# A change to a kernel

A Trainium2 kernel in raw Bass. Each change is traced through the code before it is run; then its result is given, and at the end why.

## The inputs

From the reference program:

~~~python
kernel_name = 'mk_seq_postln_d2_jaxref_r8_e1a34d'
~~~

The reference program's inputs, by name, type and shape:

~~~text
L0_attn_x: float32 [2, 512, 256]
L0_attn_Wq: float32 [256, 256]
L0_attn_Wk: float32 [256, 256]
L0_attn_Wv: float32 [256, 256]
L0_attn_Wo: float32 [256, 256]
L0_ffn_SU_ug: float32 [256]
L0_ffn_SU_dp: float32 [1024]
L0_ffn_Wscale_ug: float32 [2048]
L0_ffn_Wscale_dp: float32 [256]
L0_ffn_W_up: float32 [1024, 256]
L0_ffn_W_gate: float32 [1024, 256]
L0_ffn_W_down: float32 [256, 1024]
L1_attn_w_qkv: float32 [3072, 256]
L1_attn_w_out: float32 [256, 2048]
L1_attn_q_norm_w: float32 [64]
L1_attn_k_norm_w: float32 [64]
L1_ffn_w_gate: float32 [1024, 256]
L1_ffn_w_up: float32 [1024, 256]
L1_ffn_w_down: float32 [256, 1024]
~~~

## The kernel

This version passes the check below. Parts that the changes do not touch are left out, as marked.

~~~python
from contextlib import ExitStack
import numpy as np
import concourse.bass as bass
from concourse import mybir
ALU = mybir.AluOpType
ACT = mybir.ActivationFunctionType
AX = mybir.AxisListType
F32 = mybir.dt.float32
F32R = mybir.dt.float32r
BF16 = mybir.dt.bfloat16
P = 128
B, T, C = 2, 512, 256
KB = C // P
TT = T // P
LN_EPS = 1e-5
H0, HD0 = 16, 16
HG = 4
NHG = H0 // HG
ATTN_THRESHOLD, ATTN_EPS = -0.1, 1e-6
W0_AT = [0, 512, 896, 1152]
W0_COLS = 1280
PART_BLOCKS = [[0], [1], [2, 3]]
PART_AT = [(W0_AT[kbs[0]], sum(T - kb * P for kb in kbs)) for kbs in PART_BLOCKS]
INTER = 1024
NI = INTER // P
KV, REP, HD1 = 8, 4, 64
WIN = 64
NQ = T // WIN
GW = (REP + 1) * HD1
GV = GW + HD1
GN = GW + HD1
RMS_EPS = 1e-6
MASKED = -1e30
NIT = B * KV
TENSOR_PASS = [("turn1q", 4, 0), ("turn1k", 4), ("out1", 6, 0), ("proj1", 1, 1), ("turn_p", 5, 0), ("turn_p", 5, 2),
    ("proj1", 1, 0), ("turn_p", 5, 1), ("scores1", 4, 0), ("proj1", 1, 2), ("pv1", 5, 0), ("proj1", 1, 3), ("scores1",
    4, 1), ("turn_p", 5, 3), ("out1", 6, 1), ("pv1", 5, 1), ("turn1q", 3, 1)]
SCALAR_PASS = [("squares", 2), ("turn1q", 4, 1), ("turn1q", 4, 0), ("proj1", 1, 1), ("turn1k", 4), ("turn_p", 5, 0),
    ("proj1", 1, 0), ("turn_p", 5, 1), ("turn_p", 5, 2), ("exps", 4, 0), ("pv1", 5, 0), ("exps", 4, 1), ("proj1", 1,
    2), ("proj1", 1, 3), ("wout", 5), ("turn_p", 5, 3), ("exps", 4, 2), ("pv1", 5, 1), ("exps", 4, 3)]
VECTOR_PASS = [("values1", 2), ("probs", 5, 3), ("rope_sums", 3), ("maxima", 4, 0), ("maxima", 4, 1), ("square_sums",
    2), ("normed", 3), ("maxima", 4, 2), ("maxima", 4, 3), ("pv1", 5, 0), ("probs", 4, 0), ("probs", 4, 1),
    ("cosines", 2), ("pv1", 5, 1), ("probs", 4, 2)]
GPSIMD_PASS = [("rms_inverses", 3), ("sines", 2), ("wout", 5)]
PASSES = NIT + max(step[1] for step in TENSOR_PASS + SCALAR_PASS + VECTOR_PASS + GPSIMD_PASS)
OUT_BEHIND = max(step[1] for step in TENSOR_PASS if step[0] == "out1")
EARLY_AT = [NI + 5, NI + 6, NI + 7]
EARLY = len(EARLY_AT)
SLOTS = 3
FLAG = 2
RING = 6
FFN1_CHUNKS = [("ug1", c) for c in range(4)] + [("down1", c) for c in range(2)]
WOUT_FIRST = NIT + 1 - next(step[1] for step in SCALAR_PASS if step[0] == "wout")
CHUNKS = ([("x", 0, "split", "dve"), ("w0", 0, "split", "dve"), ("w0", 1, "split", "dve"), ("x", 1, "split", "dve"),
# ... lines 55 to 61 left out
LOADS = [k for k, ch in enumerate(CHUNKS) if ch[2] != "tree"]
CHUNK_NO = {(name, c): k for k, (name, c, _, _) in enumerate(CHUNKS)}
CHUNK_COLS = {"x": 1024, "w0": 1024, "had": P, "down0": 1024, "ug0": 1024, "msk": 1024, "eye": P,
              "qkv": KB * GV, "wout": 512, "ug1": 1024, "down1": 1024}
def counted(k, wanted):
    return sum(1 for ch in CHUNKS[:k + 1] if wanted(ch))
def has(i):
    return 0 <= i < NIT
TENSOR_FIRST = [("qk0", 0, 1), ("v0", 0), ("qk0", 0, 0), ("scores0", 0, 0, 0), ("scores0", 0, 0, 1),
# ... lines 71 to 82 left out
SCALAR_FIRST = [("chunk", ("x", 0)), ("chunk", ("w0", 0)), ("chunk", ("w0", 1)), ("qk0", 0, 1), ("v0", 0),
# ... lines 84 to 94 left out
VECTOR_FIRST = [("chunk", ("x", 0)), ("chunk", ("w0", 0)), ("chunk", ("w0", 1)), ("qk0", 0, 1), ("scales",),
# ... lines 96 to 106 left out
GPSIMD_FIRST = [("tree",), ("scores0", 0, 0, 0), ("scores0", 0, 0, 1), ("scores0", 0, 0, 2), ("scores0", 0, 1, 0),
# ... lines 108 to 149 left out
LATER = later_steps()
def post_ln_two_layers(nc, dram, out):
    with ExitStack() as ctx:
        def sem(name):
            return ctx.enter_context(nc.semaphore(name))
        def place(scope, name, shape, dt=F32):
            return scope.enter_context(nc.sbuf_tensor(name, [P] + shape, dt))
        def keep(name, shape, dt=F32):
            return place(ctx, name, shape, dt)
# ... lines 159 to 170 left out
        bias0 = keep("bias_threshold", [1])
        parity = keep("head_parity", [2])
        half = keep("minus_half", [REP * (REP + 1)])
        stats = keep("ln_stats", [TT, 6])
        mv = keep("ln_mean_var", [TT, 2])
        var_eps = keep("ln_var_eps", [TT])
        rstd = keep("ln_rstd", [TT])
        rs0 = keep("row_sums0", [TT, HG])
        ri0 = keep("row_inverse0", [TT, HG])
        with ExitStack() as s:
            ug0h = place(s, "ug0_high", [4, 1024], F32R)
# ... lines 182 to 190 left out
            wol = place(s, "wout_low", [2, 2, C], F32R)
            qt1 = place(s, "q_t", [2, NQ, 2, WIN], F32)
            kt1 = place(s, "k_t", [2, T], F32)
            pr = place(s, "probs", [4, 4, P], F32)
            end_b = nc.sbuf_base
        hold_a = keep("place_a", [(max(end_a, end_b) - nc.sbuf_base + 3) // 4])
        with ExitStack() as s:
            wt = place(s, "weights_t", [2, HG, W0_COLS], F32)
            dtmp = place(s, "down_scaled", [2, 512], F32)
            pair = place(s, "ug0_sum_difference", [1024], F32)
            end_a = nc.sbuf_base
        with ExitStack() as s:
            qkvh = place(s, "qkv_high", [KV, KB * GV], F32R)
            qkvl = place(s, "qkv_low", [KV, KB * GV], F32R)
            end_b = nc.sbuf_base
        with ExitStack() as s:
            ug1h = place(s, "ug1_high", [4, 1024], F32R)
            ug1l = place(s, "ug1_low", [4, 1024], F32R)
            dn1h = place(s, "down1_high", [2, 1024], F32R)
            dn1l = place(s, "down1_low", [2, 1024], F32R)
            end_c = nc.sbuf_base
        hold_b = keep("place_b", [(max(end_a, end_b, end_c) - nc.sbuf_base + 3) // 4])
        base_c = nc.sbuf_base
        with ExitStack() as s:
            w0h = place(s, "w0_high", [2, KB, 512], F32R)
            w0l = place(s, "w0_low", [2, KB, 512], F32R)
            w0_end = nc.sbuf_base
            q0 = place(s, "q0_t", [KB, T], F32)
            k0 = place(s, "k0_t", [KB, 2, T], F32)
            vaug = place(s, "v0_and_ones", [TT, H0, 32], F32)
            osb = place(s, "out0_t", [T], F32)
            an = place(s, "out0_rows", [TT, C], F32)
            ath = place(s, "out0_t_high", [KB, T], F32R)
            atl = place(s, "out0_t_low", [KB, T], F32R)
            ph = place(s, "prep_high", [1024], F32R)
            pl = place(s, "prep_low", [1024], F32R)
        with ExitStack() as s:
            v1 = place(s, "v1_rows", [5, 2, TT, HD1], F32)
            rot1 = place(s, "rope_cos_part", [TT, GW], F32)
            ssq = place(s, "square_sums", [TT * (REP + 1)], F32)
            rr = place(s, "rms_inverse", [2, TT * (REP + 1)], F32)
            negm = place(s, "minus_max", [4, 4], F32)
            psum1 = place(s, "prob_sums", [4, 4], F32)
            pinv = place(s, "prob_inverse", [4, 4], F32)
            place(s, "until_w0_ends", [(w0_end - nc.sbuf_base) // 4])
            ffn0_at = nc.sbuf_base
            prt = place(s, "probs_t", [4, 512], F32)
            ah = place(s, "out1_t_high", [2, T], F32R)
            al = place(s, "out1_t_low", [2, T], F32R)
            woh = place(s, "wout_high", [2, 2, C], F32R)
            ffn1_at = nc.sbuf_base
            qraw = place(s, "qkv_rows", [2, TT, GV], F32)
            rot2 = place(s, "rope_sin_part", [TT, GW], F32)
            sq = place(s, "squares", [TT, GW], F32)
            cos5 = place(s, "cos_weighted", [TT, GW], F32)
            sin5 = place(s, "sin_weighted", [TT, GW], F32)
# ... lines 247 to 250 left out
        ffn_buffers = []
        for layer, at in ((0, ffn0_at), (1, ffn1_at)):
            with ExitStack() as s:
                place(s, f"below_ffn{layer}", [(at - base_c) // 4])
                ffn_buffers.append((place(s, f"silu_gate{layer}", [2, T], F32), place(s, f"hidden{layer}", [2, T], F32),
                                    place(s, f"hidden_high{layer}", [3, T], F32R),
                                    place(s, f"hidden_low{layer}", [3, T], F32R)))
        ps = ctx.enter_context(nc.psum_tensor("psum", [P, 8, 512], F32))
# ... lines 259 to 280 left out
        hi_done = sem("high_of_bank")
# ... lines 282 to 296 left out
        def chunk_wait(eng, key):
            k = CHUNK_NO[key]
            kind, low = CHUNKS[k][2:]
            if kind != "copy":
                eng.wait_ge(ch_hi, counted(k, lambda c: c[2] != "copy"))
            eng.wait_ge(ch_lo[low], counted(k, lambda c: c[3] == low))
        def emptied(eng, *keys):
            for key in keys:
                bank, n = job[key]
                eng.wait_ge(emptied_[bank], n + 1)
        after_out = {}
        unmarked = []
        hi_no = {}
        block = ctx.enter_context(nc.Block())
        @block.tensor
        def _(pe):
            def claim(key, bank=None):
                if bank is None:
                    bank = ring_at[0] % RING
                    ring_at[0] += 1
                job[key] = (bank, fills[bank])
                if fills[bank]:
                    pe.wait_ge(emptied_[bank], fills[bank])
                fills[bank] += 1
                for out in unmarked:
                    after_out[out] = key
                unmarked.clear()
                return ps[:, bank, :], full[bank]
            def three(o, a, b_, first, last, **kw):
                (ah_, al_), (bh_, bl_) = a, b_
                nc.tensor.matmul(o, ah_, bh_, start=first, stop=False, **kw)
                nc.tensor.matmul(o, ah_, bl_, start=False, stop=False, **kw)
                return nc.tensor.matmul(o, al_, bh_, start=False, stop=last, **kw)
            acc = {}
            def x_ready(layer, b):
                if layer == 0:
                    chunk_wait(pe, ("x", b))
                else:
                    emptied(pe, *[("xt", layer, b, kb) for kb in range(KB)])
            def qk0(b, m):
                x_ready(0, b)
                chunk_wait(pe, ("w0", 0))
                for z in (1, 0):
                    o, done = claim(("qk0", b, z, m))
                    for kb in range(KB):
                        at = z * C + m * P
                        mm = three(o, (w0h[:, 0, kb, at:at + P], w0l[:, 0, kb, at:at + P]),
                                   (xh[:, b, kb, :], xl[:, b, kb, :]), kb == 0, kb == KB - 1)
                    mm.then_inc(done, 1)
            def v0(b):
                chunk_wait(pe, ("w0", 1))
                for half_ in range(2):
                    o, done = claim(("v0", b, half_))
                    for t2 in range(2):
                        t = 2 * half_ + t2
                        for kb in range(KB):
                            mm = three(o[:, t2 * C:(t2 + 1) * C],
                                       (xh[:, b, kb, t * P:(t + 1) * P], xl[:, b, kb, t * P:(t + 1) * P]),
                                       (w0h[:, 1, kb, 0:C], w0l[:, 1, kb, 0:C]), kb == 0, kb == KB - 1)
                    mm.then_inc(done, 1)
            def scores0(b, hg, part):
                m, odd = divmod(hg, 2)
                if part == 0:
                    emptied(pe, ("qk0", b, 0, m), ("qk0", b, 1, m))
                heads = [claim(("scores0", b, hg, part, h4)) for h4 in range(HG)]
                at = 0
                for kb in PART_BLOCKS[part]:
                    w = T - kb * P
                    keys = slice(kb * P, (kb + 1) * P)
                    for h4 in range(HG):
                        r = slice(32 * h4, 32 * h4 + 32)
                        mm = nc.tensor.matmul(heads[h4][0][:, at:at + w], k0[r, m, odd, keys], q0[r, m, kb * P:T],
                                              start=True, stop=True)
                        if kb == PART_BLOCKS[part][-1]:
                            mm.then_inc(heads[h4][1], 1)
                    at += w
            def pv0(b, hg, half_):
                n = b * NHG + hg
                if half_ == 0:
                    acc["pv0"] = claim(("pv0", b, hg), 6)
                    emptied(pe, ("v0", b, 0), ("v0", b, 1))
                    pe.wait_ge(vaug_set, 1)
                o, done = acc["pv0"]
                for kb in (2 * half_, 2 * half_ + 1):
                    pe.wait_ge(w_mask, TT * n + kb + 1)
                    for h4 in range(HG):
                        w = T - kb * P
                        mm = nc.tensor.matmul(o[32 * h4:32 * h4 + 32, kb * P:T], vaug[:, kb, 8 * (hg // 2) + 2 * h4 + hg % 2, :],
                                              wt[:, hg % 2, h4, W0_AT[kb]:W0_AT[kb] + w],
                                              start=kb == 0, stop=kb == TT - 1, skip_group_check=True)
                if half_:
                    mm.then_inc(done, 1)
            def turn0(b, hg):
                emptied(pe, ("pv0", b, hg))
                pe.wait_ge(const_in["identity"], 16)
                o, done = claim(("turn0", b, hg), 7)
                for t in range(TT):
                    mm = nc.tensor.transpose(o[:, t * P:(t + 1) * P], osb[:, t * P:(t + 1) * P], ident[:])
                mm.then_inc(done, 1)
            def at0(b):
                emptied(pe, *[("turn0", b, hg) for hg in range(NHG)])
                for kb in range(KB):
                    o, done = claim(("at0", b, kb))
                    for t in range(TT):
                        mm = nc.tensor.transpose(o[:, t * P:(t + 1) * P], an[:, t, kb * P:(kb + 1) * P], ident[:])
                    mm.then_inc(done, 1)
            def wo0(b):
                emptied(pe, *[("at0", b, kb) for kb in range(KB)])
                for half_ in range(2):
                    o, done = claim(("y", 0, b, half_))
                    for t2 in range(2):
                        t = 2 * half_ + t2
                        for kb in range(KB):
                            mm = three(o[:, t2 * C:(t2 + 1) * C],
                                       (ath[:, kb, t * P:(t + 1) * P], atl[:, kb, t * P:(t + 1) * P]),
                                       (w0h[:, 1, kb, C:2 * C], w0l[:, 1, kb, C:2 * C]), kb == 0, kb == KB - 1)
                    mm.then_inc(done, 1)
            def xt(layer, b):
                pe.wait_ge(xn_done, (layer - 1) * B + b + 1)
                for kb in range(KB):
                    o, done = claim(("xt", layer, b, kb))
                    for t in range(TT):
                        mm = nc.tensor.transpose(o[:, t * P:(t + 1) * P], xn[:, b * TT + t, kb * P:(kb + 1) * P],
                                                 ident[:])
                    mm.then_inc(done, 1)
            def prep_ug(c):
                chunk_wait(pe, ("ug0", c))
                for m in range(KB):
                    o, done = claim(("prep_ug", c, m))
                    nc.tensor.matmul(o, had[:], ph[:, m * 512:(m + 1) * 512], start=True, stop=False)
                    nc.tensor.matmul(o, had[:], pl[:, m * 512:(m + 1) * 512], start=False, stop=True).then_inc(done, 1)
            def prep_down(c):
                chunk_wait(pe, ("had", 0))
                chunk_wait(pe, ("down0", c))
                for m in range(2):
                    o, done = claim(("prep_down", c, m))
                    nc.tensor.matmul(o, had[:], ph[:, m * 512:(m + 1) * 512], start=True, stop=False)
                    nc.tensor.matmul(o, had[:], pl[:, m * 512:(m + 1) * 512], start=False,
                                     stop=True).then_inc(done, 1)
            def ffn(layer, n):
                sg, hf, hh, hl = ffn_buffers[layer]
# ... lines 438 to 473 left out
            def proj1(k, t):
                b, g = divmod(k, KV)
                if t == 0:
                    if g == 0:
                        x_ready(2, b)
                    chunk_wait(pe, ("qkv", g))
                o, done = claim(("proj1", k, t))
                for kb in range(KB):
                    mm = three(o[:, 0:GV], (xh[:, b, kb, t * P:(t + 1) * P], xl[:, b, kb, t * P:(t + 1) * P]),
                               (qkvh[:, g, kb * GV:(kb + 1) * GV], qkvl[:, g, kb * GV:(kb + 1) * GV]),
                               kb == 0, kb == KB - 1)
                mm.then_inc(done, 1)
            def turn1k(k):
                pe.wait_ge(qn_done, k + 1)
                o, done = claim(("turn1k", k))
                for t in range(TT):
                    mm = nc.tensor.transpose(o[:, t * P:(t + 1) * P], qn[:, t, REP * HD1:GN], ident[:])
                mm.then_inc(done, 1)
            def turn1q(k, hp):
                pe.wait_ge(qn_done, k + 1)
                o, done = claim(("turn1q", k, hp))
                for t in range(TT):
                    mm = nc.tensor.transpose(o[:, t * P:(t + 1) * P], qn[:, t, hp * P:(hp + 1) * P], ident[:])
                mm.then_inc(done, 1)
# ... lines 498 to 517 left out
            def turn_p(k, c):
                pe.wait_ge(pr_done[c], k + 1)
                o, done = claim(("turn1p", k, c))
                for q in range(4):
                    mm = nc.tensor.transpose(o[:, q * P:(q + 1) * P], pr[:, c, q, :], ident[:])
                mm.then_inc(done, 1)
            def pv1(k, half_):
                if half_ == 0:
                    pe.wait_ge(v1_done, k + 1)
                o, done = claim(("pv1", k, half_))
                emptied(pe, ("turn1p", k, 2 * half_), ("turn1p", k, 2 * half_ + 1))
                for q4 in range(4):
                    for h2 in range(2):
                        cols = slice(q4 * P, (q4 + 1) * P)
                        mm = nc.tensor.matmul(o[64 * h2:64 * h2 + 64, cols],
                                              v1[:, k % 5, 1 - q4 % 2, 2 * half_ + q4 // 2, :],
                                              prt[:, 2 * half_ + h2, cols], start=True, stop=True)
                mm.then_inc(done, 1)
# ... lines 536 to 556 left out
            def attn1(k):
                for step, behind, *part in TENSOR_PASS:
                    if has(k - behind):
                        in_pass[step](k - behind, *part)
            do = dict(qk0=qk0, v0=v0, scores0=scores0, pv0=pv0, turn0=turn0, at0=at0, wo0=wo0, xt=xt,
                      prep_ug=prep_ug, prep_down=prep_down, ffn=ffn, attn1=attn1)
            for step, *args in TENSOR_FIRST + LATER:
                if step in do:
                    do[step](*args)
        def take(eng, key):
            bank, n = job[key]
            eng.wait_ge(full[bank], n + 1)
            return ps[:, bank, :], emptied_[bank]
        def filled(eng, key):
            bank, n = job[key]
            eng.wait_ge(full[bank], n + 1)
        def rows_free(eng, k):
            if k >= 2:
                for read in (ss_done, cos_done, sin_done, v1_done):
                    eng.wait_ge(read, k - 1)
        def raw_chunk(eng, k):
            n = LOADS.index(k)
            eng.wait_ge(ch_in[n % SLOTS], 16 * (n // SLOTS + 1))
            return raw[:, n % SLOTS, 0:CHUNK_COLS[CHUNKS[k][0]]]
        def chunk_target(name, c):
            if name == "x":
                return [a[:, c].rearrange("p k t -> p (k t)") for a in (xh, xl)]
            if name == "w0":
                return [a[:, c].rearrange("p k t -> p (k t)") for a in (w0h, w0l)]
            if name in ("ug0", "down0"):
                return [ph[:], pl[:]]
            if name == "wout":
                return [a[:, c % 2].rearrange("p k t -> p (k t)") for a in (woh, wol)]
            return [a[:, c, :] for a in {"qkv": (qkvh, qkvl), "ug1": (ug1h, ug1l), "down1": (dn1h, dn1l)}[name]]
        @block.sync
        def _(sp):
            def load_chunk(n):
                k = LOADS[n]
                name, c = CHUNKS[k][:2]
                if n >= SLOTS:
                    chunk_wait(sp, CHUNKS[LOADS[n - SLOTS]][:2])
                sp.dma_start(raw[:, n % SLOTS, 0:CHUNK_COLS[name]],
                             dram[name][:, c % KV if name == "wout" else c, :]).then_inc(ch_in[n % SLOTS], 16)
            def load_const(tile, name):
                sp.dma_start(tile[:], dram[name]).then_inc(const_in[name], 16)
# ... lines 602 to 611 left out
            for b in range(B):
                rows = slice(b * TT, (b + 1) * TT)
                sp.dma_start(xn[:, rows, :], dram["x_rows"][:, rows, :]).then_inc(rows_in[b], 16)
            for n in range(SLOTS + 2, len(LOADS)):
                if CHUNKS[LOADS[n]][0] == "msk":
                    filled(sp, ("y", 0, B - 1, 1))
# ... lines 618 to 624 left out
        @block.scalar
        def _(act):
            def high(key, dst, **scale):
                o, _ = take(act, key)
                hi_no[key] = len(hi_no) + 1
                if scale:
                    nc.scalar.activation(dst, o, ACT.Copy, **scale).then_inc(hi_done, 1)
                else:
                    nc.scalar.copy(dst, o).then_inc(hi_done, 1)
            def chunk(key):
                k = CHUNK_NO[key]
                name, c, kind, low = CHUNKS[k]
                if kind == "copy":
                    return
                if kind == "split":
                    src = raw_chunk(act, k)
                elif kind == "pair":
                    act.wait_ge(pair_done, c + 1)
                    src = pair[:]
                else:
                    act.wait_ge(tree_done, 1)
                    src = tree[:, 1, 4 * c:4 * c + 4, :].rearrange("p a b -> p (a b)")
                nc.scalar.copy(chunk_target(name, c)[0], src).then_inc(ch_hi, 1)
            def qk0(b, m):
                act.wait_ge(const_in["parity"], 16)
                if b:
                    filled(act, ("scores0", b - 1, 2 * m + 1, 2, HG - 1))
                o, _ = take(act, ("qk0", b, 1, m))
                hi_no["qk0", b, 1, m] = len(hi_no) + 1
                nc.scalar.activation(k0[:, m, 0, :], o, ACT.Copy, scale=parity[:, 0:1]).then_inc(hi_done, 1)
                o, done = take(act, ("qk0", b, 0, m))
                nc.scalar.activation(q0[:, m, :], o, ACT.Copy, scale=float(HD0) ** -0.5).then_inc(done, 1)
            def v0(b):
                act.wait_ge(vaug_zero, 1)
                for half_ in range(2):
                    o, done = take(act, ("v0", b, half_))
                    nc.scalar.copy(vaug[:, 2 * half_:2 * half_ + 2, :, 0:HD0],
                                   o.rearrange("p (t h d) -> p t h d", t=2, h=H0)).then_inc(done, 1)
            def scores0(b, hg, part):
                act.wait_ge(bias_set, 1)
                at, w = PART_AT[part]
                for h4 in (0, 2):
                    o, done = take(act, ("scores0", b, hg, part, h4))
                    nc.scalar.activation(wt[:, hg % 2, h4, at:at + w], o[:, 0:w], ACT.Relu,
                                         bias=bias0[:]).then_inc(done, 1)
            def pv0(b, hg, half_):
                if half_ == 0:
                    return
                o, done = take(act, ("pv0", b, hg))
                n = b * NHG + hg
                if n:
                    filled(act, ("turn0",) + divmod(n - 1, NHG))
                nc.scalar.copy(osb[:], o).then_inc(done, 1)
            def at0(b):
                for kb in range(KB):
                    high(("at0", b, kb), ath[:, kb, :])
            def xt(layer, b):
                for kb in range(KB):
                    high(("xt", layer, b, kb), xh[:, b, kb, :])
            def prep_ug(c):
                act.wait_ge(const_in["sign_ug"], 16)
                for m in range(KB):
                    high(("prep_ug", c, m), ug0h[:, c, m * 512:(m + 1) * 512], scale=sign_ug[:, m:m + 1])
            def prep_down(c):
                for m in range(2):
                    emptied(act, ("prep_down", c, m))
                    nc.scalar.copy(dn0h[:, c, m * 512:(m + 1) * 512], dtmp[:, m, :]).then_inc(dn_hi, 1)
            def ffn(layer, n):
# ... lines 693 to 695 left out
                i = n % NI
                o, done = take(act, ("ffn", layer, n, 1))
                if n >= 2:
                    emptied(act, ("ffn", layer, n - 2, 0))
# ... lines 700 to 705 left out
            def proj1(k, t):
                rows_free(act, k)
                o, done = take(act, ("proj1", k, t))
                nc.scalar.copy(qraw[:, k % 2, t, :], o[:, 0:GV]).then_inc(done, 1)
            def squares(k):
                for t in range(TT):
                    emptied(act, ("proj1", k, t))
                if k:
                    act.wait_ge(ss_done, k)
                nc.scalar.activation(sq[:], qraw[:, k % 2, :, 0:GW], ACT.Square).then_inc(sq_done, 1)
            def turn1k(k):
                o, done = take(act, ("turn1k", k))
                nc.scalar.copy(kt1[:, k % 2, :], o).then_inc(done, 1)
            def turn1q(k, hp):
                o, done = take(act, ("turn1q", k, hp))
                nc.scalar.copy(qt1[:, k % 2, :, hp, :], o.rearrange("p (qb w) -> p qb w", qb=NQ)).then_inc(done, 1)
            def exps(k, c):
                o, done = take(act, ("scores1", k, c))
                act.wait_ge(mx_done[c], k + 1)
                if k:
                    filled(act, ("turn1p", k - 1, c))
                for q in range(4):
                    e = nc.scalar.activation(pr[:, c, q, :], o[:, q * P:(q + 1) * P], ACT.Exp,
                                             bias=negm[:, c, q:q + 1], accum_out=psum1[:, c, q:q + 1])
                e.then_inc(done, 1)
            def turn_p(k, c):
                o, done = take(act, ("turn1p", k, c))
                if k:
                    filled(act, ("pv1", k - 1, c // 2))
                nc.scalar.copy(prt[:, c, :], o).then_inc(done, 1)
            def pv1(k, half_):
                o, _ = take(act, ("pv1", k, half_))
                hi_no[("pv1", k, half_)] = len(hi_no) + 1
                nc.scalar.copy(ah[:, :, half_ * 256:(half_ + 1) * 256].rearrange("p hp (q w) -> p q hp w", q=4),
                               o.rearrange("p (q hp w) -> p q hp w", q=4, hp=2)).then_inc(hi_done, 1)
            def wout(k):
                if k >= 2:
                    for half_ in range(2):
                        filled(act, after_out[k - 2, half_])
                chunk(("wout", k))
            in_pass = dict(proj1=proj1, turn1k=turn1k, turn1q=turn1q, turn_p=turn_p, pv1=pv1, squares=squares,
                            exps=exps, wout=wout)
            def attn1(k):
                for step, behind, *part in SCALAR_PASS:
                    if has(k - behind):
                        in_pass[step](k - behind, *part)
            do = dict(chunk=chunk, qk0=qk0, v0=v0, scores0=scores0, pv0=pv0, at0=at0, xt=xt,
                      prep_ug=prep_ug, prep_down=prep_down, ffn=ffn, attn1=attn1)
            for step, *args in SCALAR_FIRST + LATER:
# ... lines 755 to 757 left out
        def _(dve):
            links = [0]
            def link(ins):
                links[0] += 1
                ins.then_inc(vlink, 1)
                dve.wait_ge(vlink, links[0])
            def low(key, dst, hi, o=None):
                o_, done = take(dve, key)
                dve.wait_ge(hi_done, hi_no[key])
                nc.vector.tensor_tensor(dst, o_ if o is None else o(o_), hi.bitcast(F32), ALU.subtract).then_inc(
                    done, 1)
            def chunk(key):
                k = CHUNK_NO[key]
                name, c, kind, lo = CHUNKS[k]
                if lo != "dve":
                    return
                if kind == "tree":
                    dve.wait_ge(tree_done, 1)
                    r = tree[:, 1, 4 * c:4 * c + 4, :].rearrange("p a b -> p (a b)")
                elif kind == "pair":
                    dve.wait_ge(pair_done, c + 1)
                    r = pair[:]
                else:
                    r = raw_chunk(dve, k)
                if kind != "copy":
                    dve.wait_ge(ch_hi, counted(k, lambda x: x[2] != "copy"))
                    hi, dst = chunk_target(name, c)
                    last = nc.vector.tensor_tensor(dst, r, hi.bitcast(F32), ALU.subtract)
                elif name == "had":
                    last = nc.vector.tensor_copy(had[:], r)
                elif name == "eye":
                    last = nc.vector.tensor_copy(eye2[:], r)
                else:
                    last = nc.vector.tensor_copy(wmask[:].rearrange("p a b -> p (a b)"), r)
                last.then_inc(ch_lo["dve"], 1)
            def qk0(b, m):
                if b:
                    filled(dve, ("scores0", b - 1, 2 * m + 1, 2, HG - 1))
                o, done = take(dve, ("qk0", b, 1, m))
                dve.wait_ge(hi_done, hi_no["qk0", b, 1, m])
                nc.vector.tensor_scalar(k0[:, m, 1, :], o, parity[:, 1:2], None, ALU.mult).then_inc(done, 1)
            def scores0(b, hg, part):
                at, w = PART_AT[part]
                for h4 in (1, 3):
                    o, done = take(dve, ("scores0", b, hg, part, h4))
                    nc.vector.tensor_scalar(wt[:, hg % 2, h4, at:at + w], o[:, 0:w], -ATTN_THRESHOLD, 0.0,
                                            ALU.add, ALU.max).then_inc(done, 1)
            def turn0(b, hg):
                o, done = take(dve, ("turn0", b, hg))
                ov = o.rearrange("p (t h w) -> p t h w", t=TT, h=HG)
                link(nc.vector.tensor_scalar(rs0[:], ov[:, :, :, HD0], ATTN_EPS, None, ALU.add))
                link(nc.vector.reciprocal(ri0[:], rs0[:]))
                nc.vector.tensor_tensor(
                    an[:].rearrange("p t (m h z d) -> p m z t h d", m=2, h=HG, z=2)[:, hg // 2, hg % 2],
                    ov[:, :, :, 0:HD0],
                    ri0[:].rearrange("p t (h a) -> p t h a", a=1).to_broadcast([P, TT, HG, HD0]),
                    ALU.mult).then_inc(done, 1)
            def at0(b):
                for kb in range(KB):
                    low(("at0", b, kb), atl[:, kb, :], ath[:, kb, :])
            def xt(layer, b):
                for kb in range(KB):
                    low(("xt", layer, b, kb), xl[:, b, kb, :], xh[:, b, kb, :])
            def ln(layer, b):
                if layer == 0:
                    dve.wait_ge(rows_in[b], 16)
                for half_ in range(2):
                    o, done = take(dve, ("y", layer, b, half_))
                    at = b * TT + 2 * half_
                    nc.vector.tensor_tensor(xn[:, at:at + 2, :], o.rearrange("p (t c) -> p t c", t=2),
                                            xn[:, at:at + 2, :], ALU.add).then_inc(done, 1)
                    emptied(dve, ("y", layer, b, half_))
                    nc.vector.bn_stats(stats[:, 2 * half_, :], xn[:, at, :])
                    link(nc.vector.bn_stats(stats[:, 2 * half_ + 1, :], xn[:, at + 1, :]))
                    for t in (2 * half_, 2 * half_ + 1):
                        last = nc.vector.bn_aggr(mv[:, t, :], stats[:, t, :])
                last.then_inc(ln_var, 1)
                dve.wait_ge(ln_var, layer * B + b + 1)
                dve.wait_ge(ln_rstd, layer * B + b + 1)
                for t in range(TT):
                    at = b * TT + t
                    last = nc.vector.tensor_scalar(xn[:, at, :], xn[:, at, :], mv[:, t, 0:1], rstd[:, t:t + 1],
                                                   ALU.subtract, ALU.mult)
                last.then_inc(xn_done, 1)
            def prep_ug(c):
                dve.wait_ge(const_in["sign_ug"], 16)
                for m in range(KB):
                    key = ("prep_ug", c, m)
                    o, done = take(dve, key)
                    dve.wait_ge(hi_done, hi_no[key])
                    cols = slice(m * 512, (m + 1) * 512)
                    nc.vector.scalar_tensor_tensor(out=ug0l[:, c, cols], in0=o, scalar=sign_ug[:, m:m + 1],
                                                   in1=ug0h[:, c, cols].bitcast(F32), op0=ALU.mult,
                                                   op1=ALU.subtract).then_inc(done, 1)
            def prep_down(c):
                dve.wait_ge(const_in["sign_dp"], 16)
                dve.wait_ge(scales_set, 1)
                for m in range(2):
# ... lines 856 to 858 left out
                    for j in range(2):
                        i = 4 * c + 2 * m + j
                        last = nc.vector.scalar_tensor_tensor(
                            out=dtmp[:, m, j * C:(j + 1) * C], in0=o[:, j * C:(j + 1) * C], scalar=sign_dp[:, i:i + 1],
                            in1=scale_dp[:], op0=ALU.mult, op1=ALU.mult)
                    last.then_inc(done, 1)
            def ffn(layer, n):
                sg, hf, hh, hl = ffn_buffers[layer]
# ... lines 867 to 872 left out
                nc.vector.scalar_tensor_tensor(out=hf[:, n % 2, :], in0=o, scalar=sc, in1=sg[:, n % 2, :],
                                               op0=ALU.mult, op1=ALU.mult).then_inc(done, 1)
                dve.wait_ge(hh_done, nn + 1)
                nc.vector.tensor_tensor(hl[:, n % 3, :], hf[:, n % 2, :], hh[:, n % 3, :].bitcast(F32),
                                        ALU.subtract).then_inc(hl_done, 1)
            def rope_tables():
                dve.wait_ge(tables_in, 32)
                for z, tab in enumerate((cos5, sin5)):
                    for t in range(TT):
                        angle = ctab[:, z, t, :].rearrange("p (a d) -> p a d", a=1)
                        for h0, h1, by in ((0, REP, float(HD1) ** -0.5), (REP, REP + 1, 1.0)):
                            cols = slice(h0 * HD1, h1 * HD1)
                            last = nc.vector.scalar_tensor_tensor(
                                out=tab[:, t, cols].rearrange("p (h d) -> p h d", d=HD1),
                                in0=nw[:, z, cols].rearrange("p (h d) -> p h d", d=HD1), scalar=by,
                                in1=angle.to_broadcast([P, h1 - h0, HD1]), op0=ALU.mult, op1=ALU.mult)
                last.then_inc(tabs_done, 1)
            def values1(k):
                slot, r = k % 5, qraw[:, k % 2]
                for t in range(TT):
                    emptied(dve, ("proj1", k, t))
                if k >= 5:
                    for half_ in range(2):
                        filled(dve, ("pv1", k - 5, half_))
                if k < 5:
                    nc.vector.memset(v1[0:HD1, slot, 1, 0, :], 0.0)
                nc.vector.tensor_copy(v1[:, slot, 0, :, :], r[:, :, GW:GV])
                nc.vector.tensor_copy(v1[0:64, slot, 1, 1:TT, :], r[64:128, 0:TT - 1, GW:GV])
                nc.vector.tensor_copy(v1[64:128, slot, 1, :, :], r[0:64, :, GW:GV]).then_inc(v1_done, 1)
            def cosines(k):
                if k:
                    dve.wait_ge(qn_done, k)
                for t in range(TT):
                    emptied(dve, ("proj1", k, t))
                if k == 0:
                    dve.wait_ge(tabs_done, 1)
                nc.vector.tensor_tensor(rot1[:], qraw[:, k % 2, :, 0:GW], cos5[:], ALU.mult).then_inc(cos_done, 1)
            def square_sums(k):
                dve.wait_ge(sq_done, k + 1)
                if k:
                    dve.wait_ge(rr_done, k)
                nc.vector.tensor_reduce(ssq[:].rearrange("p (t h) -> p t h", t=TT),
                                        sq[:].rearrange("p t (h d) -> p t h d", d=HD1), AX.X, ALU.add).then_inc(
                                            ss_done, 1)
            def rope_sums(k):
                dve.wait_ge(cos_done, k + 1)
                dve.wait_ge(sin_done, k + 1)
                nc.vector.tensor_tensor(rot1[:], rot1[:], rot2[:], ALU.add).then_inc(rope_sum, 1)
            def normed(k):
# ... lines 922 to 934 left out
                nc.vector.tensor_tensor(
                    qn[:, :, 0:REP * HD1].rearrange("p t (h d) -> p t h d", d=HD1),
                    rot1[:, :, 0:REP * HD1].rearrange("p t (h d) -> p t h d", d=HD1),
                    inverse[:, :, 0:REP, :].to_broadcast([P, TT, REP, HD1]), ALU.mult).then_inc(qn_done, 1)
            def probs(k, c):
                emptied(dve, ("scores1", k, c))
                link(nc.vector.reciprocal(pinv[:, c, :], psum1[:, c, :]))
                nc.vector.tensor_tensor(pr[:, c], pr[:, c],
                                        pinv[:, c, :].rearrange("p (q a) -> p q a", a=1).to_broadcast([P, 4, P]),
                                        ALU.mult).then_inc(pr_done[c], 1)
            def maxima(k, c):
                o, done = take(dve, ("scores1", k, c))
                nc.vector.tensor_reduce(negm[:, c, :], o.rearrange("p (q w) -> p q w", q=4), AX.X, ALU.max,
                                        negate=True).then_inc(mx_done[c], 1)
            def pv1(k, half_):
                cols = slice(half_ * 256, (half_ + 1) * 256)
                low(("pv1", k, half_), al[:, :, cols].rearrange("p hp (q w) -> p q hp w", q=4),
                    ah[:, :, cols].rearrange("p hp (q w) -> p q hp w", q=4),
                    lambda o: o.rearrange("p (q hp w) -> p q hp w", q=4, hp=2))
            in_pass = dict(pv1=pv1, maxima=maxima, probs=probs, cosines=cosines,
                           square_sums=square_sums, normed=normed, values1=values1, rope_sums=rope_sums)
            def attn1(k):
                for step, behind, *part in VECTOR_PASS:
                    if has(k - behind):
                        in_pass[step](k - behind, *part)
# ... lines 960 to 963 left out
            dve.wait_ge(vaug_zero, 1)
            nc.vector.memset(vaug[:, :, :, HD0:HD0 + 1], 1.0).then_inc(vaug_set, 1)
            def tree_step():
                for name in ("scale_ug", "scale_dp"):
                    dve.wait_ge(const_in[name], 16)
                nc.vector.tensor_scalar(scale_ug[:], scale_ug[:], float(C) ** -0.5, None, ALU.mult)
                nc.vector.tensor_scalar(scale_dp[:], scale_dp[:], float(INTER) ** -0.5, None,
                                        ALU.mult).then_inc(scales_set, 1)
            do["scales"] = tree_step
            for step, *args in VECTOR_FIRST + LATER:
# ... lines 974 to 976 left out
        def _(pool):
            links = [0]
            def link(ins):
                links[0] += 1
                ins.then_inc(plink, 1)
                pool.wait_ge(plink, links[0])
            def tree_step():
                pool.wait_ge(tree_in, 16)
                for n, st in enumerate((4, 2, 1)):
                    a = tree[:, n % 2].rearrange("p (g z s) c -> p g z (s c)", z=2, s=st)
                    o = tree[:, 1 - n % 2].rearrange("p (g z s) c -> p g z (s c)", z=2, s=st)
                    nc.gpsimd.tensor_tensor(o[:, :, 0, :], a[:, :, 0, :], a[:, :, 1, :], ALU.add)
                    last = nc.gpsimd.tensor_tensor(o[:, :, 1, :], a[:, :, 0, :], a[:, :, 1, :], ALU.subtract)
                    if st > 1:
                        link(last)
                last.then_inc(tree_done, 1)
            def pair_step(c):
                if c:
                    chunk_wait(pool, ("ug0", c - 1))
                r = raw_chunk(pool, CHUNK_NO["ug0", c])
                nc.gpsimd.tensor_tensor(pair[:, 0:512], r[:, 0:512], r[:, 512:1024], ALU.add)
                nc.gpsimd.tensor_tensor(pair[:, 512:1024], r[:, 0:512], r[:, 512:1024], ALU.subtract).then_inc(
                    pair_done, 1)
            def chunk(key):
                k = CHUNK_NO[key]
                name, c, kind, lo = CHUNKS[k]
                if lo != "pool":
                    return
                hi, dst = chunk_target(name, c)
                r = raw_chunk(pool, k)
                pool.wait_ge(ch_hi, counted(k, lambda x: x[2] != "copy"))
                nc.gpsimd.tensor_tensor(dst, r, hi.bitcast(F32), ALU.subtract).then_inc(ch_lo["pool"], 1)
            def scores0(b, hg, part):
                emptied(pool, *[("scores0", b, hg, part, h4) for h4 in range(HG)])
                for kb in PART_BLOCKS[part]:
                    w = wt[:, hg % 2, :, W0_AT[kb]:W0_AT[kb] + P]
                    nc.gpsimd.affine_select(w, w, pattern=[[0, HG], [1, P]], compare_op=ALU.is_ge, fill=0.0, base=0,
                                            channel_multiplier=-1).then_inc(w_mask, 1)
            def prep_down(c):
                for m in range(2):
                    cols = slice(m * 512, (m + 1) * 512)
                    pool.wait_ge(dn_hi, 2 * c + m + 1)
                    nc.gpsimd.tensor_tensor(dn0l[:, c, cols], dtmp[:, m, :], dn0h[:, c, cols].bitcast(F32),
                                            ALU.subtract).then_inc(dn_lo, 1)
            def ln(layer, b):
                pool.wait_ge(ln_var, layer * B + b + 1)
                link(nc.gpsimd.tensor_scalar(var_eps[:], mv[:, :, 1], LN_EPS, None, ALU.add))
                nc.gpsimd.tensor_tensor(rstd[:], var_eps[:], half[:, 0:TT], ALU.pow).then_inc(ln_rstd, 1)
            def sines(k):
# ... lines 1026 to 1034 left out
                for z in range(2):
                    last = nc.gpsimd.tensor_tensor(ov[:, :, :, z, :], rv[:, :, :, 1 - z, :], sv[:, :, :, z, :], ALU.mult)
                last.then_inc(sin_done, 1)
            def rms_inverses(k):
                pool.wait_ge(ss_done, k + 1)
                if k >= 2:
                    pool.wait_ge(qn_done, k - 1)
                r = rr[:, k % 2, :]
                link(nc.gpsimd.tensor_scalar(r, ssq[:], 1.0 / HD1, RMS_EPS, ALU.mult, ALU.add))
                nc.gpsimd.tensor_tensor(r, r, half[:], ALU.pow).then_inc(rr_done, 1)
            def wout(k):
                chunk(("wout", k))
            in_pass = dict(sines=sines, rms_inverses=rms_inverses, wout=wout)
            def attn1(k):
                for step, behind, *part in GPSIMD_PASS:
                    if has(k - behind):
                        in_pass[step](k - behind, *part)
# ... lines 1052 to 1057 left out
def constants():
# ... lines 1059 to 1066 left out
    msk[:, 0] = np.tile(np.concatenate([first] + [plain] * 7, axis=1), (2, 1))
    eye = np.zeros((P, 1, P), f)
    eye[:, 0] = np.tile(np.eye(WIN, dtype=f), (2, 2))
# ... lines 1070 to 1082 left out
def kernel(L0_attn_x, L0_attn_Wq, L0_attn_Wk, L0_attn_Wv, L0_attn_Wo, L0_ffn_SU_ug, L0_ffn_SU_dp, L0_ffn_Wscale_ug,
# ... lines 1084 to 1088 left out
    def k_rows(w):
        w = a(w).T
        return w.reshape(w.shape[0] // P, P, w.shape[1]).transpose(1, 0, 2)
    def up_gate(up, gate):
        w = np.stack([k_rows(up), k_rows(gate)], axis=2)
        w = w.reshape(P, KB, 2, 4, 2, P).transpose(0, 3, 1, 4, 2, 5)
        return w.reshape(P, 4, 1024)
# ... lines 1096 to 1125 left out
    for name, v in arrays.items():
        v = np.ascontiguousarray(v)
        feed["in_" + name] = v
        dram[name] = nc.dram_tensor("in_" + name, v.shape, mybir.dt.from_np(v.dtype), kind="ExternalInput").ap()
    out = nc.dram_tensor("out", (B, T, C), F32, kind="ExternalOutput").ap()
# ... lines 1131 to 1134 left out
~~~

## The check

Each version is built for the chip and then run in the instruction-level simulator with its race detector on. The run must end, and the outputs must be finite and agree with the reference within bounds. A version can fail by a data race, a semaphore race, a deadlock, NaN or inf, wrong values, a read of memory that it has not written, or a refusal by the build. The simulator fills memory that was never written with NaN and refuses most reads of bytes that still belong to an earlier tile.

## Change 1, to the kernel above

~~~diff
--- before.py
+++ after.py
@@ -215,8 +215,10 @@
             w0h = place(s, "w0_high", [2, KB, 512], F32R)
             w0l = place(s, "w0_low", [2, KB, 512], F32R)
             w0_end = nc.sbuf_base
-            q0 = place(s, "q0_t", [KB, T], F32)
-            k0 = place(s, "k0_t", [KB, 2, T], F32)
+            q0h = place(s, "q0_t_high", [KB, T], F32R)
+            q0l = place(s, "q0_t_low", [KB, T], F32R)
+            k0h = place(s, "k0_t_high", [KB, 2, T], F32R)
+            k0l = place(s, "k0_t_low", [KB, 2, T], F32R)
             vaug = place(s, "v0_and_ones", [TT, H0, 32], F32)
             osb = place(s, "out0_t", [T], F32)
             an = place(s, "out0_rows", [TT, C], F32)
@@ -363,12 +365,13 @@
                 for kb in PART_BLOCKS[part]:
                     w = T - kb * P
                     keys = slice(kb * P, (kb + 1) * P)
-                    for h4 in range(HG):
-                        r = slice(32 * h4, 32 * h4 + 32)
-                        mm = nc.tensor.matmul(heads[h4][0][:, at:at + w], k0[r, m, odd, keys], q0[r, m, kb * P:T],
-                                              start=True, stop=True)
-                        if kb == PART_BLOCKS[part][-1]:
-                            mm.then_inc(heads[h4][1], 1)
+                    for term, (k_, q_) in enumerate(((k0h, q0h), (k0h, q0l), (k0l, q0h))):
+                        for h4 in range(HG):
+                            r = slice(32 * h4, 32 * h4 + 32)
+                            mm = nc.tensor.matmul(heads[h4][0][:, at:at + w], k_[r, m, odd, keys], q_[r, m, kb * P:T],
+                                                  start=term == 0, stop=term == 2, skip_group_check=True)
+                            if kb == PART_BLOCKS[part][-1] and term == 2:
+                                mm.then_inc(heads[h4][1], 1)
                     at += w
             def pv0(b, hg, half_):
                 n = b * NHG + hg
@@ -649,11 +652,11 @@
                 act.wait_ge(const_in["parity"], 16)
                 if b:
                     filled(act, ("scores0", b - 1, 2 * m + 1, 2, HG - 1))
-                o, _ = take(act, ("qk0", b, 1, m))
-                hi_no["qk0", b, 1, m] = len(hi_no) + 1
-                nc.scalar.activation(k0[:, m, 0, :], o, ACT.Copy, scale=parity[:, 0:1]).then_inc(hi_done, 1)
-                o, done = take(act, ("qk0", b, 0, m))
-                nc.scalar.activation(q0[:, m, :], o, ACT.Copy, scale=float(HD0) ** -0.5).then_inc(done, 1)
+                for odd in range(2):
+                    o, _ = take(act, ("qk0", b, 1, m))
+                    hi_no["qk0", b, 1, m, odd] = len(hi_no) + 1
+                    nc.scalar.activation(k0h[:, m, odd, :], o, ACT.Copy, scale=parity[:, odd:odd + 1]).then_inc(hi_done, 1)
+                high(("qk0", b, 0, m), q0h[:, m, :], scale=float(HD0) ** -0.5)
             def v0(b):
                 act.wait_ge(vaug_zero, 1)
                 for half_ in range(2):
@@ -794,8 +797,17 @@
                 if b:
                     filled(dve, ("scores0", b - 1, 2 * m + 1, 2, HG - 1))
                 o, done = take(dve, ("qk0", b, 1, m))
-                dve.wait_ge(hi_done, hi_no["qk0", b, 1, m])
-                nc.vector.tensor_scalar(k0[:, m, 1, :], o, parity[:, 1:2], None, ALU.mult).then_inc(done, 1)
+                for odd in range(2):
+                    dve.wait_ge(hi_done, hi_no["qk0", b, 1, m, odd])
+                    last = nc.vector.scalar_tensor_tensor(out=k0l[:, m, odd, :], in0=o, scalar=parity[:, odd:odd + 1],
+                                                          in1=k0h[:, m, odd, :].bitcast(F32), op0=ALU.mult,
+                                                          op1=ALU.subtract)
+                last.then_inc(done, 1)
+                o, done = take(dve, ("qk0", b, 0, m))
+                dve.wait_ge(hi_done, hi_no["qk0", b, 0, m])
+                nc.vector.scalar_tensor_tensor(out=q0l[:, m, :], in0=o, scalar=float(HD0) ** -0.5,
+                                               in1=q0h[:, m, :].bitcast(F32), op0=ALU.mult,
+                                               op1=ALU.subtract).then_inc(done, 1)
             def scores0(b, hg, part):
                 at, w = PART_AT[part]
                 for h4 in (1, 3):
~~~

### Trace

1. The diff, hunk by hunk.
 - Allocation: `q0` and `k0` become `q0h`, `q0l`, `k0h`, `k0l` in F32R. Later names in that scope move up.
 - PE `scores0`: three terms per `kb` over four heads, into the same four claimed banks. The increment moves to `term == 2`.
 - ACT `qk0`: two scaled reads of bank `("qk0", b, 1, m)`, each incrementing `hi_done`, then `high` on `("qk0", b, 0, m)`.
 - DVE `qk0`: two residuals from the key bank, one `done`, then one residual and `done` for the query bank.

2. Space. `q0` was 2·512·4 = 4096 bytes and `k0` 8192. The four new buffers take 24576, so growth is 12288. From `base_c`, the first scope is 16384 (w0) + 24576 + 8192 (`vaug`) + 2048 (`osb`) + 4096 (`an`) + 8192 (`ath`, `atl`) + 8192 (`ph`, `pl`) = 71680. The second scope pads `v1` through `pinv` to 16384. It then adds `prt` 8192, `ah`, `al`, `woh` 12288, `qraw` 12288 and four 5120 tables, reaching 69632 before the omitted lines 247 to 250. The peak therefore grows by at most 2048 bytes, and the whole total cannot be formed from the print.

3. Overlays. Offsets from `base_c`: `q0h` 16384, `q0l` 20480, `k0h` 24576, `k0l` 32768 to 40960, `vaug` 40960, `osb` 49152, `an` 51200, `ath` 55296, `atl` 59392, `ph` 63488, `pl` 67584 to 71680. The ffn0 buffers cover 16384 to 36864, formerly `q0`, `k0` and `vaug`, now the q buffers, `k0h` and half of `k0l`.
 The old scope ended at 59392, exactly where `cos5` starts. Now `cos5` (59392 to 64512) lies over `atl` and part of `ph`, and `sin5` (64512 to 69632) over `ph` and part of `pl`. Does `rope_tables` write them before PE finishes `wo0(1)` or the prep steps? Its position is in the omitted step lists. This is a possible second fault that the print cannot decide.

4. PE operands and accumulation. Each matmul reads 32 rows of F32R SBUF starting at 0, 32, 64 or 96 and writes 128 partitions by `w` columns, at most 512 fp32, one bank. Each head has its own bank, so different row tiles do not share one. For part 0, term 0 starts each head, and terms 1 and 2 add to it. In part 2, `kb=2` fills columns 0 to 255 through all three terms, and only then does `kb=3` start at 256. Its `start` clears bits of a group that is already finished, not its data, as the Trainium skill's PSUM page says. The arithmetic is high·high + high·low + low·high, scaled by parity and by 0.25 on the proper sides.

5. PE completion signals. `mm.then_inc(heads[h4][1], 1)` runs for the last `kb` and term 2 only: one increment per head. That matches one `claim`. Matmuls complete in program order by the TensorE page, so head 3's signal also covers the earlier reads of k and q. The ACT and DVE waits for b=1, `filled(... ("scores0", 0, 2 * m + 1, 2, HG - 1))`, therefore cover all reads of half `m` before its overwrite.

6. Counting `hi_done`. For a first trip with N earlier entries, odd 0 gets N+1, odd 1 gets N+2 and the query gets N+3. Three new keys meet three increments. The five-part keys differ from the four-part query key, so none collides. The last trip (b=1, m=1) has the same form. DVE looks up exactly these names; the scalar block is traced before the vector block, so they exist.

7. Readiness of the operands. PE waits on `emptied` for both banks. DVE increments the key bank once, after odd 1, having waited for N+2. It increments the query bank once after waiting for N+3. Thus `k0h` and `q0h` are covered through DVE, and `k0l` odd 0 precedes odd 1 on a strict FIFO engine. The old ACT increment on the query bank is gone and DVE supplies its replacement, so the fill counts stay at one. No missing producer or circular wait appears here.

8. DVE operands. `scalar_tensor_tensor` takes one PSUM tensor, one SBUF tensor and a parity pointer or immediate. A VectorE instruction allows one PSUM tensor input, and the output is 4-byte SBUF. The ACT side's `const_in["parity"]` wait precedes its increments, so DVE's parity reads are ordered through `hi_done`.

9. Who reads the key bank, and when? ACT runs:
 - odd 0: `activation(k0h[:, m, 0, :], o, ...)`, increment to N+1;
 - odd 1: `activation(k0h[:, m, 1, :], o, ...)` on the same `o`, increment to N+2.
 DVE runs:
 - wait for N+1, read `o` for `k0l[:, m, 0, :]`;
 - wait for N+2, read `o` for `k0l[:, m, 1, :]`.
 Does anything separate ACT's odd 1 read from DVE's odd 0 read? ACT waits only on `full` in its second `take`, which is already met. DVE waits only for N+1, which is ACT's first read. Neither waits for the other. Both stream 512 columns over 128 partitions of one bank.

10. Are two reads harmless? The PSUM page says reads against reads are included: ScalarE and VectorE in the same bank and quadrant at once raise `PSUM_COLLISION`, and colliding readers mostly get wrong data. The removed code had one ACT read of the key bank, after which DVE waited on `hi_done`, although its `k0[:, m, 1, :]` result used nothing from ACT. That wait kept the two readers apart. The new first wait opens DVE exactly as ACT's second read becomes eligible. With b=0, m=0 or m=1 the overlap is available on the first such bank, unless DVE is running far behind. All four (b, m) trips repeat it.

11. Other shared banks. The query bank has one ACT read, incrementing to N+3, and DVE waits for N+3 before reading, so that pair is ordered. ACT reads heads 0 and 2 of `scores0` while DVE reads heads 1 and 3, in different banks.

12. Weighing. The unordered ACT and DVE reads of the `("qk0", b, 1, m)` bank come first, in the opening score work, and rest wholly on printed lines. The moved overlay of `cos5` and `sin5` is later and undecided. Accumulation, counts and values close. The forecast is a PSUM bank conflict between ACT's odd 1 read and DVE's odd 0 read, reported as a race.

Verdict before the run: it fails with a data race (chance of passing: 8 in 100).

### Result

The version failed with a data race.

~~~text
PsumBankConflict: PSUM bank conflict (core 0): DVE READ(psum) and the earlier Activation READ(psum) both use PSUM bank 0, partitions 0-31, and nothing orders them: the earlier instruction is Activation instruction #5 and engine DVE is only synchronized with Activation instructions through #4.
Prior Instruction I-4741 : ACT Activation wait:S[bank0_full]>=1 out=[dt.float32r@k0_t_high_set+1536:[[2048, 128], [1, 512]]] in=[dt.float32@psum_set:[[4096, 128], [1, 512]], 0, dt.float32@head_parity_set+1:[[2, 128], [1, 1]], 0] func=ActivationFunctionType.Copy  update:S[high_of_bank]++1
Current Instruction I-6510 : DVE TensorScalarPtr wait:S[high_of_bank]>=1 out=[dt.float32r@k0_t_low_set+1024:[[2048, 128], [1, 512]]] in=[dt.float32@psum_set:[[4096, 128], [1, 512]], dt.float32@head_parity_set:[[2, 128], [1, 1]], dt.float32@k0_t_high_set+1024:[[2048, 128], [1, 512]]] op0=AluOpType.mult reverse0=False op1=AluOpType.subtract reverse1=False apply_transpose=False is_tensor_scalar_addr=False is_scalar_tensor_tensor=True is_tensor_tensor_scan=False negate_second_output=False 
~~~

## Trying a fix

Step 9 found this fault. The earlier ACT read I-4741 is the odd 1 activation, instruction #5; DVE's odd 0 residual I-6510 waits for `high_of_bank` >= 1, reaching only #4. Both read bank 0. DVE must wait for ACT's second key read before its own first.

~~~diff
--- before.py
+++ after.py
@@ -798,6 +798,6 @@
                     filled(dve, ("scores0", b - 1, 2 * m + 1, 2, HG - 1))
                 o, done = take(dve, ("qk0", b, 1, m))
+                dve.wait_ge(hi_done, hi_no["qk0", b, 1, m, 1])
                 for odd in range(2):
-                    dve.wait_ge(hi_done, hi_no["qk0", b, 1, m, odd])
                     last = nc.vector.scalar_tensor_tensor(out=k0l[:, m, odd, :], in0=o, scalar=parity[:, odd:odd + 1],
                                                           in1=k0h[:, m, odd, :].bitcast(F32), op0=ALU.mult,
~~~

With `odd` 1's number N+2 awaited before the loop, both ACT reads of the key bank precede both DVE reads, on all four trips. ACT never waits for DVE between those reads, so no cycle arises, and no count or byte changes. What remains is the layout risk of step 3: `cos5` and `sin5` now lie over `atl`, `ph` and `pl`, and left-out lines decide whether an early table write collides there. Chance of passing: 62 in 100.

The patched version passed the check.

The run confirms that waiting for ACT's second key read orders both readers, and that `q0l` and `k0l` work in the new layout under the checker; it was not run on a chip. The patch cures the fault and gives up only the overlap of DVE's `odd` 0 residual with ACT's `odd` 1 read, which was the fault itself. The forecast left the layout risk to left-out lines; the run showed no fault there.

## Why change 1 failed

The rule comes from the Trainium skill's PSUM page: two engines may not be in one bank and quadrant at once, reads against reads included. Before the change ACT read the key bank once, and DVE's wait for that read kept the two apart. The page gives `PSUM_COLLISION` and mostly wrong data for colliding readers, so a chip would be harmed when the two overlap (not run).

The trace in hindsight. The verdict was right, and steps 9 and 10 decided it. The printed `TENSOR_FIRST` begins with `("qk0", 0, 1)`, so m=1 comes before m=0 at least for b=0; step 6's "last trip (b=1, m=1)" rests on left-out step lists. The second fault suspected in step 3, `cos5` and `sin5` over `atl`, `ph` and `pl`, stands in the same layout in the patched version; the checker found no race there, and no chip was run. That pass also leaves the space, accumulation and count checks of steps 2, 4 and 6 without objection.

To carry over. When one engine's single read of a PSUM bank becomes several, check that each of them is ordered, one way or the other, against every access of another engine to that bank and quadrant. Having the other reader's first wait cover the last of them, as here, is one way; a count that suffices for the SBUF data of one term does not keep the two engines out of the same bank.
